# A change to a kernel

A Trainium2 kernel in raw Bass. Each change is traced through the code before it is run; then its result is given, and at the end why.

## The inputs

From the reference program:

~~~python
kernel_name = 'mk_vit_tower_cls_d1_tok_img1024_r4_911b40'
~~~

The reference program's inputs, by name, type and shape:

~~~text
x: float32 [32, 3, 256, 256]
cls_tok: float32 [1, 1, 256]
L0_tok_scharr: float32 [2, 1, 3, 3]
L0_attn_W1: float32 [256, 1024]
L0_attn_b1: float32 [1024]
L0_attn_W2: float32 [256, 256]
L0_attn_b2: float32 [256]
L0_attn_gamma: float32 [256]
L0_attn_beta: float32 [256]
L0_ffn_r1_w: float32 [128, 262]
L0_ffn_r1_b: float32 [128]
L0_ffn_r2_w: float32 [32, 128]
L0_ffn_w_up: float32 [32, 1024, 256]
L0_ffn_w_down: float32 [32, 256, 512]
L0_ffn_a_up: float32 [16, 256, 256]
L0_ffn_a_down: float32 [16, 256, 128]
~~~

## The kernel

This version passes the check below. Parts that the changes do not touch are left out, as marked.

~~~python
from contextlib import ExitStack
import numpy as np
import concourse.bass as bass
from concourse import mybir
P = 128
C3 = 3
D = 256
R = 256
S = R + 1
H = 16
DH = D // H
NE = 32
# ... lines 13 to 15 left out
AINTER = 128
NG = 16
SLOTS = 384
ROW = 260
LN_EPS = 1e-5
GRAY = (0.2989, 0.587, 0.114)
# ... lines 22 to 36 left out
CEM = CFI + 3
CIO = CEM + 96
CTN = CIO + 128
# ... lines 40 to 42 left out
NC_ = CRS + 1
def constants(nb):
# ... lines 45 to 75 left out
    c[:, CIO:CIO + 128] = np.arange(128)
# ... lines 77 to 80 left out
    for st in range(3):
        c[:, CFI + st] = nb * S + st * P + p
    return c
def build(nc, x, cls_rows, w1, b1uv, b1qk, w2, b2, gb, taps, r1w, r1s, r1b, r2w, wexp, consts, out,
          NB=32, CAP=321):
    f32, f32r, bf16, i32 = mybir.dt.float32, mybir.dt.float32r, mybir.dt.bfloat16, mybir.dt.int32
# ... lines 87 to 92 left out
    with ctx:
        names = set()
        def sb(name, shape, dt=f32):
            return ctx.enter_context(nc.sbuf_tensor(name, shape, dt))
        def sem(name):
            assert name not in names
            names.add(name)
            return ctx.enter_context(nc.semaphore(name))
# ... lines 101 to 105 left out
        cst = sb("cst", [P, NC_])
        ident = cst[:, CI:CI + 128]
# ... lines 108 to 111 left out
        slot_token = sb("slot_token", [P, 3 * NE], i32)
        pre_cls = sb("pre_cls", [P, P])
        ph1 = ExitStack()
        def s1(name, shape, dt=f32):
            return ph1.enter_context(nc.sbuf_tensor(name, shape, dt))
# ... lines 117 to 142 left out
        ps_av = [ctx.enter_context(nc.psum_tensor(f"ps_av{i}", [P, 512], f32)) for i in range(2)]
        ps_f = [ctx.enter_context(nc.psum_tensor(f"ps_f{i}", [P, 512], f32)) for i in range(2)]
        def wait(eng, s, value):
            if isinstance(value, int) and value <= 0:
                return
            eng.wait_ge(s, value)
        def mm3(o, lhs, rhs, first, last):
            lh, ll = lhs
            rh, rl = rhs
            nc.tensor.matmul(o, lh, rh, start=first, stop=False)
# ... lines 153 to 173 left out
        loaded, r1s_loaded, filled = sem("loaded"), sem("r1s_loaded"), sem("filled")
        su_dve, su_act, su_pool, su_pe = sem("su_dve"), sem("su_act"), sem("su_pool"), sem("su_pe")
        with nc.Block() as block:
            loads = [
                (cst[:, :], consts), (w1f, w1.rearrange("(k p) n -> p k n", p=P)), (w2f, w2.rearrange("(k p) n -> p k n", p=P)),
# ... lines 179 to 209 left out
            def _(dve):
# ... lines 211 to 219 left out
                nc.vector.tensor_copy(fill[:, :, ROW - 1].bitcast(i32), cst[:, CFI:CFI + 3])
# ... lines 221 to 223 left out
                link(nc.vector.tensor_scalar(clsn, clsf, mv["z"][:, 0, 0:1], rs["z"][:, 0:1], ALU.subtract, ALU.mult))
# ... lines 225 to 230 left out
                nc.vector.tensor_tensor(w1s[:, 1, :, :], w1f, w1s[:, 0, :, :].bitcast(f32), ALU.subtract)
                nc.vector.tensor_tensor(w2s[:, 1, :, :], w2g, w2s[:, 0, :, :].bitcast(f32), ALU.subtract)
                nc.vector.tensor_tensor(r1ws[:, 1, :, :], r1f, r1ws[:, 0, :, :].bitcast(f32), ALU.subtract)
                for dy in range(3):
                    for dx in range(3):
                        for o in range(2):
                            dst = bandf[0:96, dx, 64 * o:64 * o + 64]
                            shift = cst[0:96, CSH + 64 * dy:CSH + 64 * dy + 64]
# ... lines 239 to 245 left out
                nc.vector.tensor_tensor(band[:, 1, :, :], bandf[0:96], band[:, 0, :, :].bitcast(f32), ALU.subtract)
# ... lines 247 to 250 left out
                link(nc.vector.tensor_tensor(bias2[:, :], ps_av[0][:, 0:256], b2f, ALU.add))
                dve.wait_ge(su_act, 1)
                for m, src in enumerate((2, 0)):
                    for a in range(2):
                        last = nc.vector.tensor_scalar(kqf[:, m, a, :], cst[:, CMK + 128 * a:CMK + 128 * a + 128],
                                                       qkcf[:, src + a, 0:1], None, ALU.mult)
                dve.wait_ge(su_pool, 2)
                link(nc.vector.tensor_tensor(
                    vcf[0:96, :].rearrange("p (tl a x) -> p tl a x", tl=8, a=2)[:, :, :, 0:16],
                    cst[0:96, CMV:CMV + 512].rearrange("p (tl a x) -> p tl a x", tl=8, a=2)[:, :, :, 0:16],
# ... lines 261 to 264 left out
                nc.vector.tensor_tensor(kc[:, 1, :, :], kqf[:, 0, :, :], kc[:, 0, :, :].bitcast(f32), ALU.subtract)
                nc.vector.tensor_tensor(qc[:, 1, :, :], kqf[:, 1, :, :], qc[:, 0, :, :].bitcast(f32), ALU.subtract)
                vrow = vc[32:64, :, :].rearrange("p t c -> p (t c)")
                nc.vector.tensor_tensor(vrow, vcf[32:64, :], vrow.bitcast(f32), ALU.subtract)
                dve.wait_ge(r1s_loaded, 16)
                nc.vector.tensor_scalar(r1st[:, :], r1st[:, :], cst[0:96, CRS:CRS + 1], None, ALU.mult)
# ... lines 271 to 275 left out
            def _(pe):
# ... lines 277 to 288 left out
                for kt in range(2):
                    last = nc.tensor.matmul(ps_av[0][:, 0:256], betaf[:, kt, :], w2f[:, kt, :], start=kt == 0, stop=kt == 1)
                last.then_inc(su_pe, 1)
                pe.wait_ge(su_dve, 14)
                for a in range(2):
                    last = nc.tensor.matmul(ps_av[1][0:32, 0:16], qkcf[:, a, :], kqf[:, 0, a, 0:16], start=a == 0, stop=a == 1)
                last.then_inc(su_pe, 1)
            @block.scalar
            def _(act):
# ... lines 298 to 304 left out
                nc.scalar.activation(sccf[0:32, :], ps_av[1][0:32, 0:16], ACT.Silu).then_inc(su_act, 1)
# ... lines 306 to 337 left out
        x_loaded, gray_a, gray_sum, gray_hi, gray_split = (sem(n) for n in ("x_loaded", "gray_a", "gray_sum", "gray_hi", "gray_split"))
        halo_loaded, conv_done, abs_done, h0_done, h0b_done = (sem(n) for n in ("halo_loaded", "conv_done", "abs_done", "h0_done", "h0b_done"))
        stat_a, ve_a, rs_a, xn_done, xt_ps, xt_hi, xt_done = (sem(n) for n in ("stat_a", "ve_a", "rs_a", "xn_done", "xt_ps", "xt_hi", "xt_done"))
        qk_ps, qk_act, qk_hi, qk_lo, stacked, uv_ps, uv_sum, uv_act = (sem(n) for n in ("qk_ps", "qk_act", "qk_hi", "qk_lo", "stacked", "uv_ps", "uv_sum", "uv_act"))
        cls_ps, cls_act, cls_hi, cls_ready, scores, attn, av_ps, av_out = (sem(n) for n in ("cls_ps", "cls_act", "cls_hi", "cls_ready", "scores", "attn", "av_ps", "av_out"))
        va_done, va_sum, crow_done, crow_out, avt_ps, y_done = (sem(n) for n in ("va_done", "va_sum", "crow_done", "crow_out", "avt_ps", "y_done"))
        stat_z, ve_z, rs_z, z_done, zt_ps, zt_hi, zt_done, w2_ps, h2_done, h2_out = (sem(n) for n in ("stat_z", "ve_z", "rs_z", "z_done", "zt_ps", "zt_hi", "zt_done", "w2_ps", "h2_done", "h2_out"))
        stat_h, ve_h, rs_h, xf_done, xf_out, axf_done = (sem(n) for n in ("stat_h", "ve_h", "rs_h", "xf_done", "xf_out", "axf_done"))
        stat_x, mean_sq, var_sq, sq_root, st_done, xft_ps, xft_hi, xft_done, stt_done, r1_ps, pre_done = (sem(n) for n in ("stat_x", "mean_sq", "var_sq", "sq_root", "st_done", "xft_ps", "xft_hi", "xft_done", "stt_done", "r1_ps", "pre_done"))
        pre_out = sem("pre_out")
        bna, bnz, bnh, bnx = (sem(n) for n in ("bna", "bnz", "bnh", "bnx"))
        def has(m):
            return not isinstance(m, int) or 0 <= m < NB
# ... lines 351 to 363 left out
        def st_count(m):
            return av_count(m + 2, 1) if not isinstance(m, int) or m < NB - 2 else 4 * NB + m - (NB - 2) + 1
        UNITS = ["E", "A0", "D0", "D1", "B0", "B1", "B2", "D2", "A1", "B3", "D3", "G0", "B4", "D4"]
        LAG = {"E": 0, "G": -2, "D": -1, "B": 1, "A": 2}
        READ = {"E": (cls_act, 1, 1), "G0": (pre_done, 1, 1), "D0": (y_done, 2, 1), "D1": (y_done, 2, 2),
                "B0": (xt_done, 1, 1), "A0": (abs_done, 2, 1), "A1": (abs_done, 2, 2),
                "B1": (qk_act, 2, 1), "B2": (qk_act, 2, 2), "B3": (uv_sum, 2, 1), "B4": (uv_sum, 2, 2),
                "D2": (zt_done, 1, 1), "D3": (h2_done, 1, 1), "D4": (xft_done, 1, 1)}
# ... lines 372 to 388 left out
        def _(pe):
# ... lines 390 to 400 left out
            def transposes(n, unit, src, ready, value, done):
                pe.wait_ge(ready, value)
# ... lines 403 to 407 left out
                last.then_inc(done, 1)
# ... lines 409 to 426 left out
            def cls_scores(n, m):
# ... lines 428 to 430 left out
                for kind, st in ((0, kc), (1, qc)):
                    for a in range(2):
                        last = mm3(bank("E")[:, 256 * kind:256 * kind + 256], (st[:, 0, a, :], st[:, 1, a, :]),
# ... lines 434 to 444 left out
            def weighted(n, r, m, t):
# ... lines 446 to 454 left out
                o = ps_av[t % 2]
# ... lines 456 to 471 left out
            def body(n, r):
# ... lines 473 to 507 left out
                if has(e):
# ... lines 509 to 511 left out
                    for hf in range(2):
                        last = nc.tensor.transpose(ps_av[1][0:NST, 256 + 128 * hf:384 + 128 * hf], stats8[:, hf, :], ident)
# ... lines 514 to 551 left out
        def _(act):
            def body(n, r):
# ... lines 554 to 594 left out
                if has(gm):
                    act.wait_ge(x_loaded, 32 * (gm + 1))
                    wait(act, gray_split, gm)
                    nc.scalar.activation(g[:, :, :], xb[:, :, 0, :], ACT.Copy,
                                         scale=float(np.float32(GRAY[0]) / 2)).then_inc(gray_a, 1)
# ... lines 600 to 615 left out
                if has(e):
                    act.wait_ge(r1_ps, e + 1)
                    wait(act, pre_out, 16 * e)
                    nc.scalar.activation(pre[:, :], bank("G0")[:, 0:256], ACT.Copy).then_inc(pre_done, 1)
# ... lines 620 to 631 left out
        def _(dve):
# ... lines 633 to 642 left out
            def normalise(dst, src, k, done):
                nc.vector.tensor_scalar(dst[:, 0, :], src[:, 0, :], mv[k][:, 0, 0:1], rs[k][:, 0:1], ALU.subtract, ALU.mult)
                nc.vector.tensor_scalar(dst[:, 1, :], src[:, 1, :], mv[k][:, 1, 0:1], rs[k][:, 1:2], ALU.subtract,
                                        ALU.mult).then_inc(done, 1)
            def split_t(dst, src, m, hi, done):
                nc.vector.tensor_copy(dst[:, 0, :, :].rearrange("p k t -> p (k t)"), src).then_inc(hi, 1)
                dve.wait_ge(hi, m + 1)
                nc.vector.tensor_tensor(dst[:, 1, :, :].rearrange("p k t -> p (k t)"), src,
                                        dst[:, 0, :, :].rearrange("p k t -> p (k t)").bitcast(f32), ALU.subtract).then_inc(done, 1)
            def body(n, r):
                a, b, c, d, e, gm = n + 2, n + 1, n, n - 1, n - 2, n + 3
                if has(c):
# ... lines 655 to 658 left out
                    nc.vector.tensor_tensor(cls_s[64:96, :], clc[64:96, 0:256], cls_s[64:96, :].bitcast(f32),
                                            ALU.subtract).then_inc(cls_ready, 1)
# ... lines 661 to 679 left out
                if has(gm):
# ... lines 681 to 690 left out
                    nc.vector.tensor_tensor(ghl[:, 2:4, :], g[:, :, :], ghl[:, 0:2, :].bitcast(f32),
                                            ALU.subtract).then_inc(gray_split, 1)
                def av_read(t):
                    dve.wait_ge(av_ps, av_count(c, t))
                    if t == 0:
                        wait(dve, avt_ps, 2 * c)
                        wait(dve, va_sum, c)
                        nc.vector.tensor_tensor(
                            va[:, :, :].rearrange("p k (h d) -> p k h d", d=DH),
                            uv[r % 2][:, :, 256:512].rearrange("p k (h d) -> p k h d", d=DH),
                            ps_av[0][:, 256:288].rearrange("p (k h) -> p k h", k=2).unsqueeze(3).to_broadcast([P, 2, H, DH]),
                            ALU.mult).then_inc(va_done, 1)
                    nc.vector.tensor_copy(avs[:, t, :], ps_av[t % 2][:, 0:256]).then_inc(av_out, 1)
# ... lines 704 to 720 left out
                if has(e):
                    dve.wait_ge(av_ps, st_count(e))
                    nc.vector.tensor_copy(stt[0:NST, :], ps_av[1][0:NST, 256:512]).then_inc(stt_done, 1)
# ... lines 724 to 763 left out
                if has(c):
                    av_read(2)
                    wait(dve, crow_out, 16 * c)
                    nc.vector.tensor_copy(crow[0:1, :], ps_av[0][0:1, 256:512]).then_inc(crow_done, 1)
# ... lines 768 to 783 left out
        def _(pool):
            def rsqrt(k, ready, done, m):
                pool.wait_ge(ready, m + 1)
                nc.gpsimd.tensor_tensor(rs[k][:, :], ve[k][:, :], n05[:, 0:2], ALU.pow).then_inc(done, 1)
            def body(n, r):
# ... lines 789 to 796 left out
                if has(b):
                    for kind in range(2):
                        pool.wait_ge(qk_hi, 2 * b + kind + 1)
                        nc.gpsimd.tensor_tensor(qkl[:, 2 * kind:2 * kind + 2, :], qk[:, 2 * kind:2 * kind + 2, :],
                                                qkh[:, 2 * kind:2 * kind + 2, :].bitcast(f32), ALU.subtract).then_inc(qk_lo, 1)
# ... lines 802 to 816 left out
        def _(sp):
            def load_x(m):
                wait(sp, gray_split, m)
                for hf in range(2):
                    sp.dma_start(xb[:, hf, :, :], x[bass.ds(m, 1), :, hf * 128:hf * 128 + 128, :].rearrange(
                        "o c p w -> p (o c) w")).then_inc(x_loaded, 16)
            def body(n, r):
                a, b, c, d, e, gm = n + 2, n + 1, n, n - 1, n - 2, n + 3
                if isinstance(n, int) and n == -3:
                    load_x(0)
                nx = n + 4
                if has(nx) and (not isinstance(nx, int) or nx > 0):
                    load_x(nx)
                if has(b):
                    for kind, (dst, slots) in enumerate(((qs, "hhl"), (ks, "hlh"))):
                        sp.wait_ge(qk_hi, 2 * b + kind + 1)
                        sp.wait_ge(qk_lo, 2 * b + kind + 1)
                        for a2 in range(2):
                            for s, part in enumerate(slots):
# ... lines 836 to 838 left out
                                sp.dma_start(o.bitcast(f32), (qkh if part == "h" else qkl)[:, 2 * kind + a2, :].bitcast(f32)).then_inc(stacked, 16)
# ... lines 840 to 849 left out
                if has(d):
                    sp.wait_ge(h2_done, d + 1)
                    for hf in range(2):
                        sp.dma_start(out[bass.ds(d * S + 1 + 128 * hf, 128), :], h2[:, hf, :]).then_inc(h2_out, 16)
                    sp.wait_ge(xf_done, d + 1)
                    for hf in range(2):
                        sp.dma_start(token_rows[bass.ds(2 * d * P + hf * P, P), 0:D], xf[:, hf, :]).then_inc(xf_out, 16)
                if has(e):
                    sp.wait_ge(pre_done, e + 1)
                    sp.dma_start(pre_dram[bass.ds(e, 1), :, :].rearrange("o p t -> (o p) t"), pre[:, :]).then_inc(pre_out, 16)
                if has(c):
                    sp.wait_ge(crow_done, c + 1)
                    sp.dma_start(cls_av[bass.ds(c, 1), :], crow[0:1, :]).then_inc(crow_out, 16)
# ... lines 863 to 878 left out
        NQ = NT + 1
        hid = [at_all[:, 0:2].rearrange("p i a k q -> p (i a k q)"), at_all[:, 2:4].rearrange("p i a k q -> p (i a k q)"),
               h0b_all[:, :, :, :].rearrange("p i a q -> p (i a q)"), uv_all[:, :, :, :].rearrange("p i a q -> p (i a q)")]
        hid_load = [sem(f"hid_load{c}") for c in range(4)]
        hid_act = sem("hid_act")
# ... lines 884 to 887 left out
        cls_load, ct_dve, ct_pe, ct_pool, ct_act, cls_var, cls_out = (sem(n) for n in ("cls_load", "ct_dve", "ct_pe", "ct_pool", "ct_act", "cls_var", "cls_out"))
# ... lines 889 to 904 left out
        def _(dve):
# ... lines 906 to 917 left out
            link(nc.vector.tensor_scalar(z[B, 0, :], y[B, 0, :], mv["z"][B, 0, 0:1], rs["z"][B, 0:1], ALU.subtract, ALU.mult), Z_)
# ... lines 919 to 921 left out
            link(nc.vector.tensor_tensor(zt[:, 1, :, 0:128], zps, zt[:, 0, :, 0:128].bitcast(f32), ALU.subtract), ZT_)
# ... lines 923 to 927 left out
            link(nc.vector.tensor_scalar(xf[B, 0, :], h2[B, 0, :], mv["h"][B, 0, 0:1], rs["h"][B, 0:1], ALU.subtract, ALU.mult), XF_)
# ... lines 929 to 944 left out
            nc.vector.tensor_tensor(xft[:, 1, :, 0:128], zps, xft[:, 0, :, 0:128].bitcast(f32), ALU.subtract)
            link(nc.vector.tensor_copy(stt[0:NST, 0:128], ps_av[0][0:NST, 0:128]), XT_)
# ... lines 947 to 972 left out
        def _(pe):
# ... lines 974 to 993 left out
            nc.tensor.transpose(ps_av[0][0:NST, 0:128], stats8[:, 0, :], ident).then_inc(ct_pe, 1)
# ... lines 995 to 1001 left out
            nc.tensor.matmul(ps_av[1][:, 0:NE], pre_cls[:, :], r2w_sb[:, :], start=True, stop=True)
        classes.close()
        ph1.close()
        WAU = 2 * 2 * INTER
        WDN = WAU + 2 * 2 * AINTER
        WCOL = WDN + 5 * D
        WMID = WDN // 2
        raw_stack = ExitStack()
        raw = [raw_stack.enter_context(nc.sbuf_tensor(f"raw{i}", [P, WCOL], f32)) for i in range(2)]
        up_load = [sem("up_load0"), sem("up_load1")]
        down_load = [sem("down_load0"), sem("down_load1")]
        router = ExitStack()
        def s2(name, shape, dt=f32):
            return router.enter_context(nc.sbuf_tensor(name, shape, dt))
        prob = s2("prob", [P, NQ, NE])
        work = s2("work", [P, NQ, NE])
        first = s2("first", [P, NQ, NE])
# ... lines 1019 to 1027 left out
        slot_i = [s2(f"slot_i{k}", [P, NQ], i32) for k in range(2)]
        hi_i = [s2(f"hi_i{k}", [P, NQ], i32) for k in range(2)]
        lo_i = [s2(f"lo_i{k}", [P, NQ], i32) for k in range(2)]
# ... lines 1031 to 1043 left out
        cut = s2("cut", [P, 1], i32)
        cand = s2("cand", [P, 1], i32)
        bitf = s2("bitf", [P, 1])
        biti = s2("biti", [P, 1], i32)
        base = s2("base", [P, 1], i32)
# ... lines 1049 to 1051 left out
        takei = s2("takei", [P, 1], i32)
# ... lines 1053 to 1055 left out
        banks = [ps_av[0], ps_av[1], ps_f[0], ps_f[1]]
        iota_m = cst[:, CIE:CIE + NE].unsqueeze(1).to_broadcast([P, NQ, NE])
# ... lines 1058 to 1063 left out
        rt_act, rt_pe, rt_dve, rt_pool, sign_done, signs, meta_out = (sem(n) for n in ("rt_act", "rt_pe", "rt_dve", "rt_pool", "sign_done", "signs", "meta_out"))
# ... lines 1065 to 1077 left out
        def _(sp):
            for m in range(2):
                sp.dma_start(raw[m][:, 0:WDN], wexp[m, :, 0:WDN]).then_inc(up_load[m], 16)
            sp.dma_start(raw[0][:, WDN:WCOL], wexp[0, :, WDN:WCOL]).then_inc(down_load[0], 16)
# ... lines 1082 to 1087 left out
        def _(act):
            act.wait_ge(rt_dve, D_LOG)
            nc.scalar.activation(prob[:, :, :], work[:, :, :], ACT.Exp).then_inc(rt_act, 1)
            def sign(b):
                act.wait_ge(rt_dve, b * PER + D_SEA)
                nc.scalar.activation(sgn[:, :], score_e[:, SCV:CH], ACT.Sign, bias=cand[:, 0:1].bitcast(f32), scale=-1.0).then_inc(sign_done, 1)
                act.wait_ge(sign_done, b + 1)
                nc.scalar.activation(above[:, SCV:CH], sgn[:, :], ACT.Sign, bias=halves[:, 0:1], scale=-1.0,
# ... lines 1096 to 1100 left out
            for k in range(2):
                act.wait_ge(rt_dve, D_HOT + 2 * k + 1)
                nc.scalar.activation(hi_p[k][:, :, :], at_hi[k][:, :, :], ACT.Copy, scale=cst[:, CP1:CP1 + 1]).then_inc(rt_act, 1)
        @block.tensor
        def _(pe):
# ... lines 1106 to 1111 left out
            nc.tensor.matmul(ps_s[0][:, 0, 0, 0:JN], clsk[0:32, :], cst[0:32, CTJ:CTJ + JN], start=True, stop=True).then_inc(rt_pe, 1)
            def total(b):
                pe.wait_ge(rt_dve, b * PER + (D_SEA + 1))
                nc.tensor.matmul(ps_s[1][:, 0, 0, 0:1], cst[:, CBE:CBE + 128], cnt[:, 0:1], start=True, stop=False)
                pe.wait_ge(signs, b + 1)
                nc.tensor.matmul(ps_s[1][:, 0, 0, 0:1], cst[:, CBH:CBH + 128], cnt_act[:, 0:1], start=False, stop=True).then_inc(rt_pe, 1)
# ... lines 1118 to 1122 left out
            nc.tensor.matmul(ps_s[1][:, 0, 0, 0:1], cst[:, CBE:CBE + 128], cnt[:, 1:2], start=True, stop=True)
            nc.tensor.matmul(ps_s[1][:, 0, 0, 1:2], cst[:, CLE:CLE + 128], cnt[:, 2:3], start=True, stop=True).then_inc(rt_pe, 1)
            pe.wait_ge(rt_dve, D_SEL)
            nc.tensor.matmul(ps_s[1][:, 0, 0, 2:3], cst[:, CLE:CLE + 128], cnt[:, 3:4], start=True, stop=True).then_inc(rt_pe, 1)
# ... lines 1127 to 1131 left out
            nc.tensor.matmul(ps_av[0][0:NB, 0:NE], clsk[:, 0:NB], cst[:, CBE:CBE + NE], start=True, stop=True).then_inc(rt_pe, 1)
            for k in range(2):
                pe.wait_ge(rt_dve, D_HOT + 2 * k + 2)
                for half, (rhs, ready, count) in enumerate(((hi_p[k], rt_act, 2 + k), (hi_t[k], rt_pool, k + 1))):
                    pe.wait_ge(ready, count)
# ... lines 1137 to 1141 left out
        def _(dve):
# ... lines 1143 to 1151 left out
            link(nc.vector.tensor_reduce(top[:, NT:NQ], ps_av[1][:, 0:NE], AX.X, ALU.max))
            for k, n in groups:
                nc.vector.tensor_tensor(work[:, 32 * k:32 * k + n, :], tiles(k, n),
                                        top[:, 32 * k:32 * k + n].unsqueeze(2).to_broadcast([P, n, NE]), ALU.subtract)
            link(nc.vector.tensor_tensor(work[:, NT, :], ps_av[1][:, 0:NE], top[:, NT:NQ].to_broadcast([P, NE]), ALU.subtract), D_LOG)
# ... lines 1157 to 1161 left out
            link(nc.vector.tensor_tensor(work[:, :, :], prob[:, :, :], wide(v1), ALU.is_equal))
            link(nc.vector.tensor_tensor(work[:, :, :], work[:, :, :], iota_m, ALU.mult))
            link(nc.vector.tensor_reduce(e0m[:, :], work[:, :, :], AX.X, ALU.min))
            link(nc.vector.tensor_tensor(first[:, :, :], iota_m, wide(e0m), ALU.is_equal))
            link(nc.vector.scalar_tensor_tensor(flat(score_t), flat(first), -2.0, flat(prob), ALU.mult, ALU.add))
            link(nc.vector.tensor_reduce(v2[:, :], score_t[:, :, :], AX.X, ALU.max))
            link(nc.vector.tensor_tensor(work[:, :, :], score_t[:, :, :], wide(v2), ALU.is_equal))
            link(nc.vector.tensor_tensor(work[:, :, :], work[:, :, :], iota_m, ALU.mult))
            link(nc.vector.tensor_reduce(e1m[:, :], work[:, :, :], AX.X, ALU.min))
            link(nc.vector.tensor_tensor(second[:, :, :], iota_m, wide(e1m), ALU.is_equal))
            link(nc.vector.tensor_tensor(work[:, :, :], first[:, :, :], second[:, :, :], ALU.add))
# ... lines 1173 to 1176 left out
            nc.vector.tensor_copy(meta[:, :, 3].bitcast(i32), cst[:, CTI:CTI + NQ])
# ... lines 1178 to 1180 left out
            link(nc.vector.tensor_tensor(clsk[0:32, :].rearrange("p (c e) -> p c e", c=4),
                                         score_t[0:32, NT, :].unsqueeze(1).to_broadcast([32, 4, NE]),
                                         cst[0:32, CTK:CTK + 4].unsqueeze(2).to_broadcast([32, 4, NE]), ALU.mult), D_SE)
# ... lines 1184 to 1212 left out
            link(nc.vector.tensor_scalar(level[:, :], score_e[:, :], cut[:, 0:1].bitcast(f32), None, ALU.is_equal, ALU.add,
# ... lines 1214 to 1219 left out
            link(nc.vector.scalar_tensor_tensor(above[:, :], above[:, :], 0.0, level[:, :], ALU.add, ALU.add, accum_out=cnt[:, 3:4]), D_SEL)
            dve.wait_ge(rt_pe, P_SEL)
            link(nc.vector.tensor_copy(lim[:, 2:3], ps_s[1][:, 0, 0, 2:3]))
            link(nc.vector.tensor_tensor_scan(rank[:, :], above[:, :], above[:, :], lim[:, 2:3], ALU.add, ALU.bypass))
            link(nc.vector.scalar_tensor_tensor(level[:, :], rank[:, :], cst[:, CSB:CSB + 1], above[:, :], ALU.add, ALU.mult))
            link(nc.vector.tensor_tensor(clsk[:, 0:NB].rearrange("p (c j) -> p c j", c=4),
                                         level[:, :].rearrange("p (j s) -> p j s", s=S)[:, :, 0].unsqueeze(1).to_broadcast([P, 4, JN]),
                                         cst[:, CTM:CTM + NB].rearrange("p (c j) -> p c j", c=4), ALU.mult), D_V)
            dve.wait_ge(rt_pe, P_V)
            for onehot, wk in ((first, work), (second, prob)):
                for g_, n in groups:
                    nc.vector.tensor_tensor(wk[:, 32 * g_:32 * g_ + n, :], tiles(g_, n), onehot[:, 32 * g_:32 * g_ + n, :], ALU.mult)
                last = nc.vector.tensor_tensor(wk[0:NB, NT, :], ps_av[0][0:NB, 0:NE], onehot[0:NB, NT, :], ALU.mult)
            link(last)
            for k, wk in enumerate((work, prob)):
                nc.vector.tensor_reduce(slot_f[k][:, 0:NT], wk[:, 0:NT, :], AX.X, ALU.add)
                last = nc.vector.tensor_reduce(v1[0:NB, k:k + 1], wk[0:NB, NT, :], AX.X, ALU.add)
            link(last)
            for k in range(2):
                nc.vector.tensor_scalar(slot_f[k][:, 0:NT], slot_f[k][:, 0:NT], float(OOB), None, ALU.add)
                last = nc.vector.tensor_scalar(slot_f[k][0:NB, NT:NQ], v1[0:NB, k:k + 1], float(OOB), None, ALU.add)
            link(last)
            for k in range(2):
                last = nc.vector.tensor_copy(slot_i[k][:, :], slot_f[k][:, :])
            link(last)
            for k in range(2):
                nc.vector.tensor_scalar(hi_i[k][:, :], slot_i[k][:, :], 7, None, ALU.arith_shift_right)
                last = nc.vector.tensor_scalar(lo_i[k][:, :], slot_i[k][:, :], P - 1, None, ALU.bitwise_and)
            link(last)
            for k in range(2):
                nc.vector.tensor_copy(slot_hi[k][:, :], hi_i[k][:, :])
                last = nc.vector.tensor_copy(slot_lo[k][:, :], lo_i[k][:, :])
            link(last, D_HOT)
            for k in range(2):
                link(nc.vector.tensor_tensor(at_hi[k][:, :, :], cst[:, CIO:CIO + 3 * NE].unsqueeze(1).to_broadcast([P, NQ, 3 * NE]),
                                             slot_hi[k][:, :].unsqueeze(2).to_broadcast([P, NQ, 3 * NE]), ALU.is_equal))
                link(nc.vector.tensor_tensor(at_lo[k][:, :, :], cst[:, CIO:CIO + P].unsqueeze(1).to_broadcast([P, NQ, P]),
                                             slot_lo[k][:, :].unsqueeze(2).to_broadcast([P, NQ, P]), ALU.is_equal))
            dve.wait_ge(rt_pe, P_INV)
            nc.vector.tensor_scalar(vacant[:, :], ps_f[0][:, 0:3 * NE], 0.0, None, ALU.is_equal)
            link(nc.vector.tensor_scalar(source[:, :], ps_f[1][:, 0:3 * NE], float(P), -1.0, ALU.mult, ALU.add))
            nc.vector.tensor_tensor(vacant[:, :], vacant[:, :], cst[:, CEM:CEM + 3 * NE], ALU.mult)
            link(nc.vector.tensor_tensor(source[:, :], source[:, :], ps_f[0][:, 0:3 * NE], ALU.add))
            link(nc.vector.tensor_tensor(slot_token[:, :], source[:, :], vacant[:, :], ALU.add))
        @block.gpsimd
        def _(pool):
            for k in range(2):
                pool.wait_ge(rt_dve, D_HOT + 2 * k + 1)
                nc.gpsimd.tensor_tensor(hi_t[k][:, :, :], at_hi[k][:, :, :],
                                        cst[:, CTN:CTN + NQ].unsqueeze(2).to_broadcast([P, NQ, 3 * NE]), ALU.mult).then_inc(rt_pool, 1)
        block_stack.close()
        router.close()
        CW = CAP + CAP % 2
        slot_tiles = [(s0, min(P, CW - s0)) for s0 in range(0, CW, P)]
        ST = len(slot_tiles)
        experts = ExitStack()
        def s3(name, shape, dt=f32):
            return experts.enter_context(nc.sbuf_tensor(name, shape, dt))
        whi = [s3(f"whi{i}", [P, WCOL], f32r) for i in range(2)]
        wlo = [s3(f"wlo{i}", [P, WCOL], f32r) for i in range(2)]
        xe = [s3(f"xe{i}", [P, ST, ROW]) for i in range(2)]
        xet = [s3(f"xet{i}", [P, 2, 2, CW], f32r) for i in range(2)]
        hs = [s3(f"hs{i}", [P, 2, 5, CW], f32r) for i in range(2)]
        sg = [s3(f"sg{i}", [P, CW]) for i in range(2)]
        hm = [s3(f"hm{i}", [P, CW]) for i in range(2)]
        ye = [s3(f"ye{i}", [P, ST, D]) for i in range(2)]
        weight = [s3(f"weight{i}", [P, ST]) for i in range(2)]
        is0 = [s3(f"is0{i}", [P, ST]) for i in range(2)]
        wd = [s3(f"wd{i}", [P, ST]) for i in range(2)]
# ... lines 1289 to 1300 stand in the diff
            for n in range(-1, 4):
                body(n, n % 2)
            with eng.Fori(0, (NE - 8) // 2) as i:
                for k in range(2):
                    body(i * 2 + (4 + k), k)
            for n in range(NE - 4, NE + 1):
                body(n, n % 2)
        block_stack = ExitStack()
        block = block_stack.enter_context(nc.Block())
        def load_count(m, r, per):
            return (m // 2 + 1) * per if isinstance(m, int) else (m + (2 - r)) * (per // 2)
        @block.sync
# ... lines 1313 to 1323 stand in the diff
                    load_down(n + 1, 1 - r)
                load_up(n + 3, 1 - r)
            expert_steps(sp, body)
        @block.tensor
# ... lines 1328 to 1335 stand in the diff
                for part in range(2):
                    for kt in range(2):
                        if j < 4:
                            col = kt * 1024 + part * INTER + j * 128
                        else:
                            col = WAU + kt * 2 * AINTER + part * AINTER
                        last = mm3(ps_s[b][:, part, :, :].rearrange("p k q -> p (k q)")[:, 0:CW],
                                   (whi[r][:, col:col + 128], wlo[r][:, col:col + 128]),
# ... lines 1344 to 1352 stand in the diff
                        col = WDN + j * D
                        last = mm3(ps_av[(ST * r + st) % 2][0:w, 0:D], (hs[r][:, 0, j, s0:s0 + w], hs[r][:, 1, j, s0:s0 + w]),
                                   (whi[r][:, col:col + D], wlo[r][:, col:col + D]), j == 0, j == 4)
                    last.then_inc(down_ps, 1)
            def body(n, r):
                if there(n):
                    up(n, r, 0)
                    up(n, r, 1)
                if there(n + 1):
                    pe.wait_ge(xe_load[1 - r], load_count(n + 1, 1 - r, 16 * ST))
                    wait(pe, xet_done, n + 1)
                    for kt in range(2):
                        for st, (s0, w) in enumerate(slot_tiles):
                            last = nc.tensor.transpose(ps_f[kt][:, s0:s0 + w], xe[1 - r][0:w, st, kt * 128:kt * 128 + 128], ident[0:w, 0:w])
                    last.then_inc(xet_ps, 1)
                if there(n - 1):
                    down(n - 1, 1 - r)
# ... lines 1370 to 1376 stand in the diff
        def _(act):
            def gate(n, r, j):
                act.wait_ge(up_ps, 5 * n + j + 1)
# ... lines 1380 to 1416 stand in the diff
            def hidden(n, r, j):
                b = (5 * r + j) % 2
                dve.wait_ge(gate_act, 5 * n + j + 1)
                wait(dve, down_ps, ST * (n - 1))
                o = ps_s[b][:, 1, :, :].rearrange("p k q -> p (k q)")[:, 0:CW]
                wait(dve, h_lo, 5 * n + j - 1)
                if j < 4:
# ... lines 1424 to 1448 stand in the diff
                if there(n):
                    hidden(n, r, 0)
                    hidden(n, r, 1)
                if there(n + 1):
                    dve.wait_ge(xet_ps, n + 2)
                    for kt in range(2):
                        last = nc.vector.tensor_copy(xet[1 - r][:, 0, kt, :], ps_f[kt][:, 0:CW])
                    last.then_inc(xet_hi, 1)
                    dve.wait_ge(xet_hi, n + 2)
# ... lines 1458 to 1476 stand in the diff
        def _(pool):
            last_row = pool.to_reg(NTOK + SLOTS - 1)
            last_token = pool.to_reg(NQ * P + SLOTS - 1)
            def carry(count):
                wait(pool, carried, count)
                nc.gpsimd.tensor_tensor(spare[:, :], ident[0:1, 0:1], ident[0:1, 0:1], ALU.add).then_inc(carried, 1)
            def adds_before(n):
                return max(0, n) if isinstance(n, int) else n
            def gathers_before(n):
                return min(NE, n + 2) if isinstance(n, int) else n + 2
            def gather(m, r):
                first = 3 * m if isinstance(m, int) else bass.ds(3 * m, ST)
                places = slot_token[:, first:first + ST] if isinstance(m, int) else slot_token[:, first]
                nc.gpsimd.tensor_copy(which[r][:, :], places).then_inc(which_ready, 1)
                pool.wait_ge(which_ready, m + 1)
                wait(pool, xet_ps, m - 1)
                wait(pool, w_ready, m - 1)
                wait(pool, tok_ready, m - 1)
                carry(m if isinstance(m, int) and m < 2 else m + ST * adds_before(m - 2))
                for st in range(ST):
                    nc.gpsimd.indirect_dma_start(
                        out=xe[r][:, st, :], out_offset=None, in_=token_rows,
                        in_offset=bass.IndirectOffsetOnAxis(ap=which[r][:, st:st + 1], axis=0),
                        bounds_check=last_token, oob_is_err=True).then_inc(xe_load[r], 16)
            def body(n, r):
# ... lines 1502 to 1515 stand in the diff
                        nc.gpsimd.indirect_dma_start(
# ... lines 1517 to 1522 stand in the diff
            pool.wait_ge(added, 16 * ST * NE)
        block_stack.close()
        experts.close()
        raw_stack.close()
def layouts(x, cls_tok, scharr, W1, b1, W2, b2, gamma, beta, r1_w, r1_b, r2_w, w_up, w_down, a_up, a_down):
    def by_lane(t):
        return t.reshape(t.shape[:-1] + (2, H // 2, DH)).swapaxes(-1, -2).reshape(t.shape[:-1] + (D,))
    def spread(t):
        return np.broadcast_to(t.reshape(1, -1), (P, t.size))
    def k_tiles(t):
        e, o, i = t.shape
        return t.transpose(0, 2, 1).reshape(e, i // P, P, o).transpose(0, 2, 1, 3).reshape(e, P, i // P * o)
    def two(t):
        return np.repeat(t, NE // NG, 0)
    arrays = dict(
        x=x, cls_rows=spread(cls_tok),
        w1=np.concatenate([W1[:, 0:2 * D], by_lane(W1[:, 2 * D:3 * D]), by_lane(W1[:, 3 * D:4 * D])], 1),
        b1uv=spread(b1[0:2 * D]),
        b1qk=np.concatenate([by_lane(b1[2 * D:3 * D]), by_lane(b1[3 * D:4 * D])]).reshape(4, P).T,
        w2=W2, b2=spread(b2),
        gb=np.concatenate([gamma.reshape(2, P).T, beta.reshape(2, P).T], 1),
        taps=spread(scharr), r1w=r1_w.T[0:D], r1s=r1_w.T[D:], r1b=r1_b.reshape(HID, 1), r2w=r2_w.T,
        wexp=np.concatenate([k_tiles(w_up), two(k_tiles(a_up)), k_tiles(w_down), two(k_tiles(a_down))], 2),
        consts=constants(x.shape[0]))
    return {k: np.ascontiguousarray(v) for k, v in arrays.items()}
def kernel(x, cls_tok, L0_tok_scharr, L0_attn_W1, L0_attn_b1, L0_attn_W2, L0_attn_b2, L0_attn_gamma, L0_attn_beta,
           L0_ffn_r1_w, L0_ffn_r1_b, L0_ffn_r2_w, L0_ffn_w_up, L0_ffn_w_down, L0_ffn_a_up, L0_ffn_a_down):
    import concourse.bacc as bacc
    from concourse.bass_utils import run_bass_kernel_spmd
    given = (x, cls_tok, L0_tok_scharr, L0_attn_W1, L0_attn_b1, L0_attn_W2, L0_attn_b2, L0_attn_gamma, L0_attn_beta,
             L0_ffn_r1_w, L0_ffn_r1_b, L0_ffn_r2_w, L0_ffn_w_up, L0_ffn_w_down, L0_ffn_a_up, L0_ffn_a_down)
    laid = layouts(*[np.asarray(t) for t in given])
    nb = laid["x"].shape[0]
    nc = bacc.Bacc("TRN2", target_bir_lowering=False, num_devices=1)
    arrays, args = {}, []
    for name, a in laid.items():
        arrays[f"in_{name}"] = a
        args.append(nc.dram_tensor(f"in_{name}", a.shape, mybir.dt.from_np(a.dtype), kind="ExternalInput").ap())
    args.append(nc.dram_tensor("out_rows", [nb * S + SLOTS, D], mybir.dt.float32, kind="ExternalOutput").ap())
    build(nc, *args, NB=nb, CAP=int(CAP_FACTOR * nb * S / NE))
    r = run_bass_kernel_spmd(nc, [arrays], core_ids=[0])
    return r.results[0]["out_rows"][0:nb * S].reshape(nb, S, D)
~~~

## The check

Each version is built for the chip and then run in the instruction-level simulator with its race detector on. The run must end, and the outputs must be finite and agree with the reference within bounds. A version can fail by a data race, a semaphore race, a deadlock, NaN or inf, wrong values, a read of memory that it has not written, or a refusal by the build. The simulator fills memory that was never written with NaN and refuses most reads of bytes that still belong to an earlier tile.

## Change 1, to the kernel above

~~~diff
--- before.py
+++ after.py
@@ -1289,12 +1289,15 @@
         which = [s3(f"which{i}", [P, ST], i32) for i in range(2)]
         tok = [s3(f"tok{i}", [P, ST], i32) for i in range(2)]
         spare = s3("spare_pool", [1, 1])
-        enum = s3("enum", [P, 1])
         xe_load = [sem("xe_load0"), sem("xe_load1")]
         w_hi_up, w_hi_dn, w_lo_up, w_lo_dn, xet_ps, xet_hi, xet_done = (sem(n) for n in ("w_hi_up", "w_hi_dn", "w_lo_up", "w_lo_dn", "xet_ps", "xet_hi", "xet_done"))
         up_ps, gate_act, h_done, h_hi, h_lo, down_ps, ye_done = (sem(n) for n in ("up_ps", "gate_act", "h_done", "h_hi", "h_lo", "down_ps", "ye_done"))
-        is_first, w_diff, w_part, w_ready, tok_ready, added = (sem(n) for n in ("is_first", "w_diff", "w_part", "w_ready", "tok_ready", "added"))
-        enum_set, carried, which_ready = sem("enum_set"), sem("carried"), sem("which_ready")
+        w_part, w_ready, tok_ready, added = (sem(n) for n in ("w_part", "w_ready", "tok_ready", "added"))
+        carried, which_ready = sem("carried"), sem("which_ready")
+        UPP, DNP = 4, 2
+        WPC = WDN // UPP
+        up_piece = [(WPC * i, WPC * i + WPC) for i in range(UPP)]
+        dn_piece = [(WDN + 640 * i, WDN + 640 * i + 640) for i in range(DNP)]
         def there(m):
             return not isinstance(m, int) or 0 <= m < NE
         def expert_steps(eng, body):
@@ -1313,11 +1316,11 @@
         def _(sp):
             def load_up(m, r):
                 if there(m):
-                    wait(sp, w_lo_up, 2 * (m - 1))
+                    wait(sp, w_lo_up, UPP * (m - 1))
                     sp.dma_start(raw[r][:, 0:WDN], wexp[bass.ds(m, 1), :, 0:WDN].rearrange("o p w -> (o p) w")).then_inc(up_load[r], 16)
             def load_down(m, r):
                 if there(m):
-                    wait(sp, w_lo_dn, m - 1)
+                    wait(sp, w_lo_dn, DNP * (m - 1))
                     sp.dma_start(raw[r][:, WDN:WCOL], wexp[bass.ds(m, 1), :, WDN:WCOL].rearrange("o p w -> (o p) w")).then_inc(down_load[r], 16)
             def body(n, r):
                 if not isinstance(n, int) or n >= 0:
@@ -1328,8 +1331,8 @@
         def _(pe):
             def up(n, r, j):
                 if j == 0:
-                    pe.wait_ge(w_hi_up, 2 * n + 2)
-                    pe.wait_ge(w_lo_up, 2 * n + 2)
+                    pe.wait_ge(w_hi_up, UPP * (n + 1))
+                    pe.wait_ge(w_lo_up, UPP * (n + 1))
                     pe.wait_ge(xet_done, n + 1)
                 b = (5 * r + j) % 2
                 wait(pe, h_done, 5 * n + j - 1)
@@ -1344,9 +1347,10 @@
                                    (xet[r][:, 0, kt, :], xet[r][:, 1, kt, :]), kt == 0, kt == 1)
                 last.then_inc(up_ps, 1)
             def down(m, r):
+                pe.wait_ge(h_hi, 5 * m + 5)
                 pe.wait_ge(h_lo, 5 * m + 5)
-                pe.wait_ge(w_hi_dn, m + 1)
-                pe.wait_ge(w_lo_dn, m + 1)
+                pe.wait_ge(w_hi_dn, DNP * (m + 1))
+                pe.wait_ge(w_lo_dn, DNP * (m + 1))
                 for st, (s0, w) in enumerate(slot_tiles):
                     wait(pe, ye_done, ST * m + st - 1)
                     for j in range(5):
@@ -1370,7 +1374,6 @@
                 if there(n):
                     up(n, r, 2)
                     up(n, r, 3)
-                if there(n):
                     up(n, r, 4)
             expert_steps(pe, body)
         @block.scalar
@@ -1380,37 +1383,54 @@
                 wait(act, h_done, 5 * n + j - 1)
                 b = (5 * r + j) % 2
                 nc.scalar.activation(sg[b][:, :], ps_s[b][:, 0, :, :].rearrange("p k q -> p (k q)")[:, 0:CW], ACT.Silu).then_inc(gate_act, 1)
-            def split(m, r, part):
+            def hidden_hi(n, r, j):
+                act.wait_ge(h_done, 5 * n + j + 1)
+                wait(act, down_ps, ST * (n - 1))
+                nc.scalar.activation(hs[r][:, 0, j, :], hm[(5 * r + j) % 2][:, :], ACT.Copy).then_inc(h_hi, 1)
+            def split_up(m, r, k):
                 if not there(m):
                     return
-                if part == 0:
+                if k == 0:
                     act.wait_ge(up_load[r], load_count(m, r, 16))
                     wait(act, up_ps, 5 * (m - 1))
-                if part == 2:
+                lo, hi = up_piece[k]
+                nc.scalar.activation(whi[r][:, lo:hi], raw[r][:, lo:hi], ACT.Copy).then_inc(w_hi_up, 1)
+            def split_down(m, r, k):
+                if not there(m):
+                    return
+                if k == 0:
                     act.wait_ge(down_load[r], load_count(m, r, 16))
                     wait(act, down_ps, ST * (m - 1))
-                lo, hi = ((0, WMID), (WMID, WDN), (WDN, WCOL))[part]
-                nc.scalar.activation(whi[r][:, lo:hi], raw[r][:, lo:hi], ACT.Copy).then_inc(w_hi_dn if part == 2 else w_hi_up, 1)
+                lo, hi = dn_piece[k]
+                nc.scalar.activation(whi[r][:, lo:hi], raw[r][:, lo:hi], ACT.Copy).then_inc(w_hi_dn, 1)
+            def weigh(m, r, st):
+                if not there(m):
+                    return
+                if st == 0:
+                    act.wait_ge(w_ready, m + 1)
+                    wait(act, added, 16 * ST * (m - 1))
+                w = slot_tiles[st][1]
+                act.wait_ge(down_ps, ST * m + st + 1)
+                nc.scalar.activation(ye[r][0:w, st, :], ps_av[(ST * r + st) % 2][0:w, 0:D], ACT.Copy,
+                                     scale=weight[r][0:w, st:st + 1]).then_inc(ye_done, 1)
             def body(n, r):
-                split(n + 1, 1 - r, 0)
                 if there(n):
-                    gate(n, r, 0)
-                split(n + 1, 1 - r, 1)
+                    for j in range(2):
+                        gate(n, r, j)
+                        hidden_hi(n, r, j)
+                split_up(n + 1, 1 - r, 0)
+                split_up(n + 1, 1 - r, 1)
+                weigh(n - 1, 1 - r, 0)
+                split_up(n + 1, 1 - r, 2)
+                split_up(n + 1, 1 - r, 3)
+                weigh(n - 1, 1 - r, 1)
+                split_down(n, r, 0)
+                weigh(n - 1, 1 - r, 2)
+                split_down(n, r, 1)
                 if there(n):
-                    gate(n, r, 1)
-                split(n, r, 2)
-                if there(n - 1):
-                    act.wait_ge(w_ready, n)
-                    wait(act, added, 16 * ST * (n - 2))
-                    for st, (s0, w) in enumerate(slot_tiles):
-                        act.wait_ge(down_ps, ST * (n - 1) + st + 1)
-                        nc.scalar.activation(ye[1 - r][0:w, st, :], ps_av[(ST * (1 - r) + st) % 2][0:w, 0:D], ACT.Copy,
-                                             scale=weight[1 - r][0:w, st:st + 1]).then_inc(ye_done, 1)
-                if there(n):
-                    gate(n, r, 2)
-                if there(n):
-                    gate(n, r, 3)
-                    gate(n, r, 4)
+                    for j in range(2, 5):
+                        gate(n, r, j)
+                        hidden_hi(n, r, j)
             expert_steps(act, body)
         @block.vector
         def _(dve):
@@ -1424,25 +1444,18 @@
                     nc.vector.tensor_tensor(hm[b][:, :], o, sg[b][:, :], ALU.mult).then_inc(h_done, 1)
                 else:
                     nc.vector.scalar_tensor_tensor(hm[b][:, :], o, 0.05, sg[b][:, :], ALU.mult, ALU.mult).then_inc(h_done, 1)
-                dve.wait_ge(h_done, 5 * n + j + 1)
-                nc.vector.tensor_copy(hs[r][:, 0, j, :], hm[b][:, :]).then_inc(h_hi, 1)
                 dve.wait_ge(h_hi, 5 * n + j + 1)
                 nc.vector.tensor_tensor(hs[r][:, 1, j, :], hm[b][:, :], hs[r][:, 0, j, :].bitcast(f32), ALU.subtract).then_inc(h_lo, 1)
+            def split_lo(piece, done, ready, count, r):
+                lo, hi = piece
+                dve.wait_ge(ready, count)
+                nc.vector.tensor_tensor(wlo[r][:, lo:hi], raw[r][:, lo:hi], whi[r][:, lo:hi].bitcast(f32), ALU.subtract).then_inc(done, 1)
             def row_weight(m, r):
                 dve.wait_ge(xe_load[r], load_count(m, r, 16 * ST))
-                if not isinstance(m, int) or m > 0:
-                    wait(dve, w_ready, m)
-                    nc.vector.tensor_scalar(enum[:, :], enum[:, :], 1.0, None, ALU.add).then_inc(enum_set, 1)
-                else:
-                    nc.vector.memset(enum[:, :], 0.0).then_inc(enum_set, 1)
-                dve.wait_ge(enum_set, m + 1)
                 wait(dve, ye_done, ST * (m - 1))
-                nc.vector.tensor_scalar(is0[r][:, :], xe[r][:, :, D + 2], enum[:, 0:1], None, ALU.is_equal).then_inc(is_first, 1)
-                dve.wait_ge(is_first, m + 1)
-                nc.vector.tensor_scalar(wd[r][:, :], is0[r][:, :], -1.0, 1.0, ALU.mult, ALU.add).then_inc(w_diff, 1)
-                dve.wait_ge(w_diff, m + 1)
-                nc.vector.tensor_tensor(is0[r][:, :], is0[r][:, :], xe[r][:, :, D], ALU.mult)
-                nc.vector.tensor_tensor(wd[r][:, :], wd[r][:, :], xe[r][:, :, D + 1], ALU.mult).then_inc(w_part, 1)
+                mine = cst[:, CIO + m:CIO + m + 1] if isinstance(m, int) else cst[:, bass.ds(m + CIO, 1)]
+                nc.vector.scalar_tensor_tensor(is0[r][:, :], xe[r][:, :, D + 2], mine, xe[r][:, :, D], ALU.is_equal, ALU.mult)
+                nc.vector.scalar_tensor_tensor(wd[r][:, :], xe[r][:, :, D + 2], mine, xe[r][:, :, D + 1], ALU.not_equal, ALU.mult).then_inc(w_part, 1)
                 dve.wait_ge(w_part, m + 1)
                 nc.vector.tensor_tensor(weight[r][:, :], is0[r][:, :], wd[r][:, :], ALU.add).then_inc(w_ready, 1)
             def body(n, r):
@@ -1458,19 +1471,16 @@
                     for kt in range(2):
                         last = nc.vector.tensor_tensor(xet[1 - r][:, 1, kt, :], ps_f[kt][:, 0:CW], xet[1 - r][:, 0, kt, :].bitcast(f32), ALU.subtract)
                     last.then_inc(xet_done, 1)
+                    for k in range(UPP):
+                        split_lo(up_piece[k], w_lo_up, w_hi_up, UPP * (n + 1) + k + 1, 1 - r)
                 if there(n):
-                    dve.wait_ge(w_hi_dn, n + 1)
-                    nc.vector.tensor_tensor(wlo[r][:, WDN:WCOL], raw[r][:, WDN:WCOL], whi[r][:, WDN:WCOL].bitcast(f32),
-                                            ALU.subtract).then_inc(w_lo_dn, 1)
-                    hidden(n, r, 2)
+                    for k in range(DNP):
+                        split_lo(dn_piece[k], w_lo_dn, w_hi_dn, DNP * n + k + 1, r)
                 if there(n + 1):
                     row_weight(n + 1, 1 - r)
                 if there(n):
+                    hidden(n, r, 2)
                     hidden(n, r, 3)
-                if there(n + 1):
-                    wait(dve, added, 16 * ST * n)
-                    nc.vector.tensor_copy(tok[1 - r][:, :], xe[1 - r][:, :, D + 3].bitcast(i32)).then_inc(tok_ready, 1)
-                if there(n):
                     hidden(n, r, 4)
             expert_steps(dve, body)
         @block.gpsimd
@@ -1502,14 +1512,8 @@
                 if isinstance(n, int) and n == -1:
                     gather(0, 0)
                     gather(1, 1)
-                if there(n + 1):
-                    for part, (lo, hi) in enumerate(((0, WMID), (WMID, WDN))):
-                        pool.wait_ge(w_hi_up, 2 * (n + 1) + part + 1)
-                        nc.gpsimd.tensor_tensor(wlo[1 - r][:, lo:hi], raw[1 - r][:, lo:hi], whi[1 - r][:, lo:hi].bitcast(f32),
-                                                ALU.subtract).then_inc(w_lo_up, 1)
                 if there(n - 1):
                     pool.wait_ge(tok_ready, n)
-                    wait(pool, added, 16 * ST * (n - 1))
                     for st, (s0, w) in enumerate(slot_tiles):
                         pool.wait_ge(ye_done, ST * (n - 1) + st + 1)
                         carry(ST * (n - 1) + st + gathers_before(n))
@@ -1517,6 +1521,10 @@
                             out=out, out_offset=bass.IndirectOffsetOnAxis(ap=tok[1 - r][0:w, st:st + 1], axis=0),
                             in_=ye[1 - r][0:w, st, :], in_offset=None, bounds_check=last_row, oob_is_err=True,
                             compute_op=ALU.add).then_inc(added, 16)
+                if there(n):
+                    pool.wait_ge(xe_load[r], load_count(n, r, 16 * ST))
+                    wait(pool, added, 16 * ST * (n - 1))
+                    nc.gpsimd.tensor_copy(tok[r][:, :], xe[r][:, :, D + 3].bitcast(i32)).then_inc(tok_ready, 1)
                 if there(n + 2) and (not isinstance(n, int) or n >= 0):
                     gather(n + 2, r)
             expert_steps(pool, body)
~~~

### Trace

1. The diff, hunk by hunk.
 - Names: drops `enum`, `enum_set`, `is_first` and `w_diff`; adds `UPP`=4, `DNP`=2 and the piece lists.
 - SP: the `load_up`/`load_down` waits become `UPP * (m - 1)` and `DNP * (m - 1)`.
 - PE: `up` and `down` wait for the new counts, and `down` also waits `h_hi`.
 - ACT: gains `hidden_hi` (writes `hs[r][:, 0]`), splits weights in 4+2 pieces, and moves `ye` into `weigh`.
 - DVE: loses the `hs` high copy, gains the `wlo` up pieces, rewrites `row_weight` with `cst[:, CIO+m]`, and loses `tok`.
 - Pool: loses the `wlo` work and the `added` wait before the scatter-adds; gains the `tok[r]` copy behind an `added` wait placed after them.

2. Shapes. CAP is 321, so CW = 322 and `slot_tiles` = (0,128), (128,128), (256,66); ST = 3. `down` uses `WDN + 5 * D`, which gives 1280 columns, and two pieces of 640 cover them exactly. `WPC = WDN // UPP` divides evenly because WDN is a sum of multiples of 4. No gap is left in `whi` or `wlo`.

3. Weight counts. For expert m the four up pieces bring `w_hi_up` and `w_lo_up` to 4(m+1), which `up` waits for. DVE piece k of expert n+1 waits 4(n+1)+k+1. `load_up(2)` waits 4, meaning expert 0's low parts are done, and each low part waited for its high part, so both readers of `raw[0]` have finished. Overwriting `wlo[1 - r]` is covered through ACT's `wait(act, up_ps, 5 * (m - 1))` before piece 0. The down counts work the same way with 2. These close.

4. Hidden values. For expert n, column j: ACT `gate` raises `gate_act` to 5n+j+1; DVE writes `hm[b]` and raises `h_done`; ACT `hidden_hi` waits `h_done` 5n+j+1 and raises `h_hi`; DVE waits `h_hi`, subtracts, and raises `h_lo`. Could `hm[b]` be overwritten while ACT reads it? Two columns later DVE waits `h_lo` 5n+j-1, which implies that `h_hi` came first. The high write to `hs[r]` waits `down_ps` ST*(n-1), so expert n-2 has been consumed. This closes.

5. Does the new engine order deadlock? Trip n=1. ACT does gate and hi for 0 and 1, then up pieces 0 and 1 of expert 2, then `weigh(0,0)`, which waits `down_ps` 1. PE reaches `down(0)` after `up(1,0)`, `up(1,1)` and the transposes of expert 2. `down(0)` needs `h_lo` 5, `w_hi_dn` 2 and `w_lo_dn` 2, all from bodies at n=0. The transposes need `xe_load[0]` for expert 2, from the gather in Pool body 0. PE's third slot tile waits `ye_done` 1, given by `weigh(0,0)`. DVE meanwhile waits for up pieces 3 and 4, which ACT issues after that `weigh`; PE's `down` does not need them. `row_weight(2)` waits `ye_done` 3, and ACT finishes the weighs before `gate(1,2)`. No cycle. At n=32 only `weigh(31, ...)` and the adds remain, and the `there` guards remove the rest.

6. `row_weight`. `c[:, CIO:CIO + 128] = np.arange(128)` supplies the expert number, so column CIO+m holds m for m up to 31. The first op gives (xe[D+2]==m)*xe[D] and the second (xe[D+2]!=m)*xe[D+1], which match the old `is0` and `wd` products. The loop body uses a register offset, `bass.ds(m + CIO, 1)`, as a pointer scalar. The Trainium skill does not forbid a register-held start address, and the kernel already slices `slot_token` that way on Pool. Both inputs are SBUF from partition 0. The weights remain correct.

7. `tok`. `tok[r]` for expert n is copied by Pool in body n after `pool.wait_ge(xe_load[r], load_count(n, r, 16 * ST))`, and raises `tok_ready` to n+1. The adds of body n+1 wait `tok_ready` n+1. `gather(n + 2, r)` waits `tok_ready` n+1 before overwriting `xe[r]`. The copy is SBUF to SBUF on Pool, which is legal, and row numbers of at most NTOK+383 are exact in fp32. The read order closes.

8. Now `added`. Before the change the adds of expert n-1 stood behind `wait(pool, added, 16 * ST * (n - 1))`, so all adds through n-2 had completed and at most one expert's three DMAs were in flight. That line is removed. Does anything else order expert 1's adds after expert 0's?
 - Body 1: `adds(0)` issues three DMAs. Then `tok(1)` has `wait(pool, added, 0)`, which returns at once. `gather(3)` follows, waiting `xet_ps`, `w_ready`, `tok_ready`, `which_ready` and `carried`; none of them counts a scatter-add completion.
 - Body 2: `adds(1)` waits `tok_ready` 2 and `ye_done` 4, 5, 6, plus `carried`, raised by Pool's `spare` op and not by a DMA. `ye_done` comes from `weigh(1, ...)`, where `wait(act, added, 16 * ST * (m - 1))` is 0.
 So six DMAs, expert 0's and expert 1's, may be outstanding on `added`, worth 96 in total.

9. What waits then? In Pool body 2, after `adds(1)`, `wait(pool, added, 48)` must mean that expert 0's adds have finished reading `tok[0]` before `tok(2)` overwrites it. In ACT body 3, `weigh(2,0)` waits `added` 48 before overwriting `ye[0]`, which expert 0's adds read. Can other increments meet 48? Each scatter-add posts +1 from each of the 16 engines as that engine ends. The Trainium skill's DMA page says that when two in-flight DMAs share a semaphore, an earlier target can be reached by the later DMA's engine completions, and asks for one semaphore per in-flight slot. For example, expert 0's third DMA at 10 of 16 plus 6 increments of expert 1's first DMA gives 48. The wait no longer names which DMAs finished. The same holds on a middle trip: at n=10 the target is 432 with expert 9's adds already issued.

10. The kernel elsewhere keeps two slots apart with `xe_load[2]`, `up_load[2]` and `down_load[2]`, where loads of two experts overlap. `added` has no such pair. The old wait made one semaphore sufficient; the new position, after the adds, does not.

11. The same removal touches DRAM. `compute_op=ALU.add` reads and rewrites rows of `out`, and a token routed to experts 0 and 1 is named by both. The Trainium skill says an accumulate holds nothing between its read and write, and that an earlier one's semaphore must be awaited. So a data race on `out` is possible too. Its visibility depends on which rows the two indirect lists share. The three adds within one expert were already unordered with each other in the passing version, on distinct rows, so tracking by whole tensor cannot be what flags these accesses.

12. Weighing. Steps 2 to 7 close for weights, hidden values, progress and `tok` reads. The removed `added` wait leaves two experts' scatter-adds in flight on one semaphore, and the intermediate waits of 48, 96 and so on can be met by the wrong increments. That ambiguity follows from the structure on every schedule, first at Pool body 2. The DRAM accumulate race is second, since it rests on shared rows and on how indirect writes are tracked. The forecast is a semaphore race on `added`.

Verdict before the run: it fails with a semaphore race (chance of passing: 17 in 100).

### Result

The version failed with a data race.

~~~text
RaceCondition: Single-core race (core 0)
READ(out_rows) without proper synchronization with prior op WRITE(out_rows) that updates added to 1408, but this READ only waited on added >= 1392. Both are SDMA packets (numbered per (queue, engine) ring, over the whole run, in the order their producers registered them): prior is packet #183 on SWDGE queue 0 (qPoolDynamic) engine 5; current is packet #187 on SWDGE queue 0 (qPoolDynamic) engine 5: same ring (engine 5), but no packet from #183 up to (not including) #187 carries DMB, and a bit on the later packet itself orders nothing before it. Remedy: DMB on the earlier packet (or one between  [cut]
Prior Instruction I-10863 :  PL DMACopy out=[dt.float32@out_rows_set:[[256, 8608], [1, 256]]] in=[dt.float32@ye1_set:[[768, 128], [1, 256]], dt.int32@tok1_set:[[3, 128], [1, 1]], R[Pool_val_8607_10576]] queue=qPoolDynamic mode=Copy oob_is_err=True cce_op=AluOpType.add single_packet=False ant_dge_precooked=False  update:S[added]+=16
Current Instruction I-10883 :  PL DMACopy out=[dt.float32@out_rows_set:[[256, 8608], [1, 256]]] in=[dt.float32@ye0_set+256:[[768, 128], [1, 256]], dt.int32@tok0_set+1:[[3, 128], [1, 1]], R[Pool_val_8607_10576]] queue=qPoolDynamic mode=Copy oob_is_err=True cce_op=AluOpType.add single_packet=False ant_dge_precooked=False  update:S[added]+=16
~~~

## Trying a fix

Step 11 found this fault on `out`. The prior WRITE is expert 29's first add (`ye1`, 1408 = 1392 + 16); the READ is expert 30's second (`ye0_set+256`). Pool had waited only 1392 = 48 * 29. The removed `added` wait must stand before the adds again.

~~~diff
--- before.py
+++ after.py
@@ -1515,4 +1515,5 @@
                 if there(n - 1):
                     pool.wait_ge(tok_ready, n)
+                    wait(pool, added, 16 * ST * (n - 1))
                     for st, (s0, w) in enumerate(slot_tiles):
                         pool.wait_ge(ye_done, ST * (n - 1) + st + 1)
~~~

Expert 30's adds now wait 48 * 30 = 1440, all of expert 29's increments, and no later add can fill that count early. The same order makes the waits before the `tok` copy and in `weigh` exact. Pool waits only for DMAs already issued, so no cycle appears. The run had reached expert 30 without another report; the remaining risk is a late fault in trips 31 and 32 or wrong values. Chance of passing: 91 in 100.

The patched version passed the check.

The run confirms that the restored line removes the report and that no other fault stops the run; the patched version was not run on a chip. The patch cures the fault. It gives up only the overlap of one expert's scatter-adds with the next expert's, which was possible at the last two pairs alone, 29/30 and 30/31. The later `wait(pool, added, 16 * ST * (n - 1))`, before the `tok` copy, now asks for a count already met and orders nothing more; dropping it was not run.

## Why change 1 failed

Each add reads rows of `out` before writing them. The Trainium skill's DMA page says that nothing holds the bytes in between: wait for the earlier DMA's semaphore. Within one ring, a later read is not ordered after an earlier write. Before the change, Pool's wait ahead of each expert's adds gave that order. On a chip an addition could be lost where two experts share a row (not run).

The trace in hindsight. Step 8 went wrong. It asked whether anything else orders expert 1's adds after expert 0's, listed only Pool's own waits and `ye_done`, and did not follow `ye_done` back through PE. In PE's body 2, `pe.wait_ge(xe_load[1 - r], load_count(n + 1, 1 - r, 16 * ST))` for expert 3 stands before `down(1, ...)`, and gather(3) was queued behind expert 0's adds. The skill's DMA page says that a completion increment lands after every earlier write of its engine, so this wait settles those adds and their increments, which fits a run whose first report is at expert 30.

So step 8's six outstanding DMAs, step 9's ambiguity at 48 and at 432, and step 12's waits of 48 and 96 met by the wrong increments and its "on every schedule, first at Pool body 2" were false. Step 5 has two slips that do not change its conclusion: counted from 0, as it counts the first two, the last up pieces are 2 and 3, and at n=32 PE's `down(31, ...)` remains too. Walking the last trips, where `if there(n + 2)` ends the gathers, would have shown that body 30 queues none behind expert 29's adds, so that pair 29/30 is the first loose one.

Step 11 named the right race, but step 12 ranked it second. The semaphore ambiguity can arise only later, at the two waits for 1440 that can run with expert 30's adds issued: Pool's in body 31 and ACT's in `weigh(31, 0)` (not run). The patched version has neither fault, since its restored wait keeps one expert's adds in flight.

To carry over. When a wait that orders DMAs on the same bytes is removed, trace every indirect chain that may still order them, then check the first and last trips, where a guarded instruction in that chain may not be issued.
